# Reordering weight splitting and softmax normalisation within the per-group attention schedule

A Trainium2 kernel in raw Bass, reviewed for correctness before it was run.

## The reference

~~~python
import numpy as np
import jax
import jax.numpy as jnp
def _softmax(x, axis=-1):
    return jax.nn.softmax(x, axis=axis)
def _gelu(x):
    return jax.nn.gelu(x, approximate=True)
def _silu(x):
    return jax.nn.silu(x)
def _sigmoid(x):
    return jax.nn.sigmoid(x)
def _layernorm(x, axis=-1, eps=1e-05):
    m = jnp.mean(x, axis=axis, keepdims=True)
    v = jnp.var(x, axis=axis, keepdims=True)
    return (x - m) / jnp.sqrt(v + eps)
def _scatter_add(tgt, idx, src, axis=0):
    return tgt.at[idx].add(src)
def _segment_sum(src, seg, n):
    return jax.ops.segment_sum(src, seg, n)
kernel_name = 'mk_xattn_ffn_d2_seqx_r4_3d3673'
def setup_inputs(seed: int=0):
    np.random.seed(seed)
    _w = jnp.asarray
    def _rec_inputs():
        import jax
        import jax.numpy as jnp
        _rk = jax.random.key(seed)
        x = 7.22e-05 + 1 * jax.random.normal(jax.random.fold_in(_rk, 1), (4, 512, 512), jnp.float32)
        _lenS = 512 - jax.random.randint(jax.random.fold_in(_rk, 7), (4,), 0, max(1, 512 // 4) + 1, jnp.int32)
        _lenS2 = 512 - jax.random.randint(jax.random.fold_in(_rk, 8), (4,), 0, max(1, 512 // 4) + 1, jnp.int32)
        _ctx_1024P = jax.random.normal(jax.random.fold_in(_rk, 11), (4, 16, 256), jnp.float32)
        _ctx_1024c = jax.random.dirichlet(jax.random.fold_in(_rk, 511), 0.3 * jnp.ones((16,), jnp.float32), (4, 512))
        _ctx_1024t = jnp.einsum('bsk,bkd->bsd', _ctx_1024c, _ctx_1024P)
        _ctx_1024t = _ctx_1024t * jax.lax.rsqrt(jnp.mean(jnp.square(_ctx_1024t)) + 1e-12) * 0.953939
        ctx_1024 = 2.81802e-05 + 1.00001 * (_ctx_1024t + 0.3 * jax.random.normal(jax.random.fold_in(_rk, 611), (4, 512, 256), jnp.float32))
        _validS = jnp.arange(512)[None, :] < _lenS[:, None]
        _validS2 = jnp.arange(512)[None, :] < _lenS2[:, None]
        _causal = jnp.tril(jnp.ones((512, 512), dtype=bool))
        mask_BxS2_bf1 = jnp.ones((4, 512), dtype=bool)
        return (x, ctx_1024, mask_BxS2_bf1)
    x, ctx_1024, mask_BxS2_bf1 = _rec_inputs()
    def _L0_xattn_setup():
        import jax, jax.numpy as jnp
        import numpy as np
        key = jax.random.key(seed)
        ks = jax.random.split(key, 6)
        B, L, N, C, D = (8, 128, 512, 256, 128)
        return {'teacher_logits': jax.random.normal(ks[0], (B, L, N), dtype=jnp.float32), 'teacher_features': jax.random.normal(ks[1], (B, N, C), dtype=jnp.float32), 'Wq': jax.random.normal(ks[2], (D, C), dtype=jnp.float32) * (1.0 / np.sqrt(C)), 'bq': jnp.zeros((D,), dtype=jnp.float32), 'Wk': jax.random.normal(ks[3], (D, C), dtype=jnp.float32) * (1.0 / np.sqrt(C)), 'bk': jnp.zeros((D,), dtype=jnp.float32)}
    _L0_xattn_all = _L0_xattn_setup()
    _L0_xattn_in = {k: v for k, v in _L0_xattn_all.items() if k in ('Wq', 'bq', 'Wk', 'bk')}
    del _L0_xattn_all
    def _L0_ffn_setup():
        import jax, jax.numpy as jnp
        import numpy as np
        B, S, D_IN, D_OUT = (4, 512, 512, 512)
        EPS = 1e-10
        key = jax.random.key(seed)
        kx, kw, kb = jax.random.split(key, 3)
        x = jax.random.normal(kx, (B, S, D_IN), dtype=jnp.float32)
        weight = jax.random.normal(kw, (D_OUT, D_IN), dtype=jnp.float32) * 0.02
        bias = jax.random.normal(kb, (D_OUT,), dtype=jnp.float32) * 0.02
        return {'x': x, 'weight': weight, 'bias': bias}
    _L0_ffn_all = _L0_ffn_setup()
    _L0_ffn_in = {k: v for k, v in _L0_ffn_all.items() if k in ('weight', 'bias')}
    del _L0_ffn_all
    def _L1_xattn_setup():
        import jax, jax.numpy as jnp
        import numpy as np
        N_HEADS = 16
        N_KV_HEADS = 8
        HEAD_DIM = 128
        D_TEXT = 512
        D_VISION = 256
        GROUPS = N_HEADS // N_KV_HEADS
        key = jax.random.key(seed)
        ks = jax.random.split(key, 6)
        B, T_text, T_vis = (4, 512, 144)
        text_hidden = jax.random.normal(ks[0], (B, T_text, D_TEXT), dtype=jnp.float32)
        vision_tokens = jax.random.normal(ks[1], (B, T_vis, D_VISION), dtype=jnp.float32)
        vision_mask = jnp.ones((B, T_vis), dtype=bool)
        s = 0.02
        Wq = jax.random.normal(ks[2], (D_TEXT, N_HEADS * HEAD_DIM), dtype=jnp.float32) * s
        Wk = jax.random.normal(ks[3], (D_VISION, N_KV_HEADS * HEAD_DIM), dtype=jnp.float32) * s
        Wv = jax.random.normal(ks[4], (D_VISION, N_KV_HEADS * HEAD_DIM), dtype=jnp.float32) * s
        Wo = jax.random.normal(ks[5], (N_HEADS * HEAD_DIM, D_TEXT), dtype=jnp.float32) * s
        return {'text_hidden': text_hidden, 'vision_tokens': vision_tokens, 'vision_mask': vision_mask, 'Wq': Wq, 'Wk': Wk, 'Wv': Wv, 'Wo': Wo}
    _L1_xattn_all = _L1_xattn_setup()
    _L1_xattn_in = {k: v for k, v in _L1_xattn_all.items() if k in ('Wq', 'Wk', 'Wv', 'Wo')}
    del _L1_xattn_all
    def _L1_ffn_setup():
        import jax, jax.numpy as jnp
        import numpy as np
        def _sparsify_2to4(h):
            B, S, I = h.shape
            g = h.reshape(B, S, I // 4, 4)
            a = jnp.abs(g)
            _, idx = jax.lax.top_k(a, 2)
            pos = jnp.arange(4)
            mask = (pos == idx[..., 0:1]) | (pos == idx[..., 1:2])
            return (g * mask.astype(g.dtype)).reshape(B, S, I)
        key = jax.random.key(seed)
        k1, k2, k3, k4 = jax.random.split(key, 4)
        B, S, H, I = (4, 512, 512, 2048)
        x = jax.random.normal(k1, (B, S, H), dtype=jnp.float32)
        w_gate = jax.random.normal(k2, (H, I), dtype=jnp.float32) / np.sqrt(H)
        w_up = jax.random.normal(k3, (H, I), dtype=jnp.float32) / np.sqrt(H)
        w_down = jax.random.normal(k4, (I, H), dtype=jnp.float32) / np.sqrt(I)
        return {'x': x, 'w_gate': w_gate, 'w_up': w_up, 'w_down': w_down}
    _L1_ffn_all = _L1_ffn_setup()
    _L1_ffn_in = {k: v for k, v in _L1_ffn_all.items() if k in ('w_gate', 'w_up', 'w_down')}
    del _L1_ffn_all
    return {'x': x, 'ctx_1024': ctx_1024, 'mask_BxS2_bf1': mask_BxS2_bf1, 'L0_xattn_Wq': _L0_xattn_in['Wq'], 'L0_xattn_bq': _L0_xattn_in['bq'], 'L0_xattn_Wk': _L0_xattn_in['Wk'], 'L0_xattn_bk': _L0_xattn_in['bk'], 'L0_ffn_weight': _L0_ffn_in['weight'], 'L0_ffn_bias': _L0_ffn_in['bias'], 'L1_xattn_Wq': _L1_xattn_in['Wq'], 'L1_xattn_Wk': _L1_xattn_in['Wk'], 'L1_xattn_Wv': _L1_xattn_in['Wv'], 'L1_xattn_Wo': _L1_xattn_in['Wo'], 'L1_ffn_w_gate': _L1_ffn_in['w_gate'], 'L1_ffn_w_up': _L1_ffn_in['w_up'], 'L1_ffn_w_down': _L1_ffn_in['w_down']}
def reference(x, ctx_1024, mask_BxS2_bf1, L0_xattn_Wq, L0_xattn_bq, L0_xattn_Wk, L0_xattn_bk, L0_ffn_weight, L0_ffn_bias, L1_xattn_Wq, L1_xattn_Wk, L1_xattn_Wv, L1_xattn_Wo, L1_ffn_w_gate, L1_ffn_w_up, L1_ffn_w_down):
    import jax
    import jax.numpy as jnp
    def _L0_xattn_ref(teacher_logits, teacher_features, Wq, bq, Wk, bk):
        import jax, jax.numpy as jnp
        import numpy as np
        query = jnp.einsum('bnc,dc->bnd', teacher_features, Wq) + bq
        key = jnp.einsum('bnc,dc->bnd', teacher_features, Wk) + bk
        energy = jnp.einsum('bnd,bmd->bnm', query, key)
        attention = jax.nn.softmax(energy, axis=-1)
        x_m = jnp.einsum('bln,bmn->blm', teacher_logits, attention)
        return x_m
    def _L0_ffn_ref(x, weight, bias):
        import jax, jax.numpy as jnp
        import numpy as np
        B, S, D_IN, D_OUT = (4, 512, 512, 512)
        EPS = 1e-10
        scale = jnp.mean(jnp.abs(weight))
        w_t = jnp.clip(jnp.round(weight / (scale + EPS)), -1.0, 1.0)
        w_ste = weight + jax.lax.stop_gradient(w_t * scale - weight)
        return jnp.einsum('bsi,oi->bso', x, w_ste) + bias
    def _L1_xattn_ref(text_hidden, vision_tokens, vision_mask, Wq, Wk, Wv, Wo):
        import jax, jax.numpy as jnp
        import numpy as np
        N_HEADS = 16
        N_KV_HEADS = 8
        HEAD_DIM = 128
        D_TEXT = 512
        D_VISION = 256
        GROUPS = N_HEADS // N_KV_HEADS
        B, T_text, _ = text_hidden.shape
        T_vis = vision_tokens.shape[1]
        scale = jnp.float32(np.sqrt(HEAD_DIM))
        q = (text_hidden @ Wq).reshape(B, T_text, N_HEADS, HEAD_DIM).transpose(0, 2, 1, 3)
        k = (vision_tokens @ Wk).reshape(B, T_vis, N_KV_HEADS, HEAD_DIM).transpose(0, 2, 1, 3)
        v = (vision_tokens @ Wv).reshape(B, T_vis, N_KV_HEADS, HEAD_DIM).transpose(0, 2, 1, 3)
        k = jnp.repeat(k, GROUPS, axis=1)
        v = jnp.repeat(v, GROUPS, axis=1)
        scores = jnp.einsum('bhtd,bhsd->bhts', q, k) / scale
        mask = vision_mask[:, None, None, :]
        scores = jnp.where(mask, scores, -jnp.inf)
        attn = jax.nn.softmax(scores, axis=-1)
        attn = jnp.nan_to_num(attn, nan=0.0)
        out = jnp.einsum('bhts,bhsd->bhtd', attn, v)
        out = out.transpose(0, 2, 1, 3).reshape(B, T_text, N_HEADS * HEAD_DIM)
        return out @ Wo
    def _L1_ffn_ref(x, w_gate, w_up, w_down):
        import jax, jax.numpy as jnp
        import numpy as np
        def _sparsify_2to4(h):
            B, S, I = h.shape
            g = h.reshape(B, S, I // 4, 4)
            a = jnp.abs(g)
            _, idx = jax.lax.top_k(a, 2)
            pos = jnp.arange(4)
            mask = (pos == idx[..., 0:1]) | (pos == idx[..., 1:2])
            return (g * mask.astype(g.dtype)).reshape(B, S, I)
        h = jax.nn.silu(jnp.einsum('bsh,hi->bsi', x, w_gate)) * jnp.einsum('bsh,hi->bsi', x, w_up)
        h_sparse = _sparsify_2to4(h)
        return jnp.einsum('bsi,ih->bsh', h_sparse, w_down)
    x = x + _L0_xattn_ref(_layernorm(x, axis=-1), ctx_1024, L0_xattn_Wq, L0_xattn_bq, L0_xattn_Wk, L0_xattn_bk)
    x = x + _L0_ffn_ref(_layernorm(x, axis=-1), L0_ffn_weight, L0_ffn_bias)
    x = x + _L1_xattn_ref(_layernorm(x, axis=-1), ctx_1024, mask_BxS2_bf1, L1_xattn_Wq, L1_xattn_Wk, L1_xattn_Wv, L1_xattn_Wo)
    x = x + _L1_ffn_ref(_layernorm(x, axis=-1), L1_ffn_w_gate, L1_ffn_w_up, L1_ffn_w_down)
    return x
_drawn_inputs = setup_inputs
def setup_inputs(seed=0):
    import zlib
    import numpy as np
    out = dict(_drawn_inputs(seed))
    spreads = {'L0_xattn_bq': (0.0, 0.1), 'L0_xattn_bk': (0.0, 0.8)}
    factors = {'L1_xattn_Wq': 5.242, 'L1_xattn_Wk': 5.288}
    for name, (base, spread) in spreads.items():
        noise = np.random.default_rng([zlib.crc32(name.encode()), seed]).standard_normal(out[name].shape)
        drawn = base * np.exp(spread * noise) if base else spread * noise
        out[name] = jnp.asarray(drawn.astype(out[name].dtype))
    for name, factor in factors.items():
        out[name] = (out[name] * factor).astype(out[name].dtype)
    return out
~~~

## The kernel before

This version passed the check below.

Parts that the change does not touch are left out, as marked.

~~~python
from contextlib import ExitStack
import concourse.bass as bass
from concourse import mybir
F32 = mybir.dt.float32
F32R = mybir.dt.float32r
BF16 = mybir.dt.bfloat16
U8 = mybir.dt.uint8
ALU = mybir.AluOpType
ACT = mybir.ActivationFunctionType
AX_X = mybir.AxisListType.X
P = 128
B, S, D, C = 4, 512, 512, 256
NT = S // P
KD, KC = D // P, C // P
GROUPS, HPG, DH = 8, 2, 128
HIDDEN, CHUNK = 2048, 512
CHUNKS, NR = HIDDEN // CHUNK, 4
PAIRS = B // 2
LN_EPS = 1e-5
TERNARY_EPS = 1e-10
SCORE_SCALE = float(DH) ** -0.5
MASKED = 3e38
MIN_START = 3.4e38
AREA = 92 * 256
def norm(b):
    return [("LN_STATS", b), ("LN", b)]
def scores(b, h):
    s, n = [("S", b, h, i) for i in range(NT)], [("RS", h, b, i) for i in range(NT)]
    return [s[0], s[1], s[2], n[0]], [s[3], n[1]], [n[2]], [n[3]]
def weave(b, h, g0, g1, g2, g3, g4):
    t, v = [("T", b, h, j) for j in range(NT)], [("PV", b, h, j) for j in range(NT)]
    return [t[0], t[1], *g0, v[0], t[2], *g1, v[1], t[3], *g2, v[2], *g3, v[3], *g4]
def first_layers_order():
    def ct(b):
        return [("CT", b, c) for c in range(KC)]
    def e(b):
        s, n = [("E", b, i) for i in range(NT)], [("RS", b, b, i) for i in range(NT)]
        return [s[0], s[1], s[2], n[0], s[3], n[1], n[2], n[3]]
    at = [[("AT", b, j) for j in range(NT)] for b in (0, 1)]
    xt = [[("XT", b, j) for j in range(KD)] for b in (0, 1)]
    xm = [[("XM", b, i) for i in range(NT)] for b in (0, 1)]
    fc = [[("FC", b, i) for i in range(NT)] for b in (0, 1)]
    s0, s1, s2, s3 = scores(0, 0)
    return [
        ("NO_MASK",), *ct(0), ("K0", 0), ("Q0", 0), *ct(1), *e(0), ("K0", 1), ("Q0", 1), *norm(0), ("SPLIT_W0",),
        *e(1), *at[0], *xt[0], *norm(1),
        xm[0][0], *at[1][0:2], xm[0][1], *at[1][2:4], xm[0][2], *xt[1][0:2], xm[0][3], *xt[1][2:4],
        xm[1][0], ("LN_STATS", 0), xm[1][1], ("LN", 0), ("ADD_BIAS", 0), xm[1][2], *xt[0][0:2], xm[1][3], *xt[0][2:4],
        ("LN_STATS", 1), fc[0][0], ("LN", 1), ("ADD_BIAS", 1), fc[0][1], *xt[1][0:2], fc[0][2], *xt[1][2:4], fc[0][3],
        fc[1][0], ("LN_STATS", 0), fc[1][1], ("LN", 0), ("MASK",), fc[1][2], *xt[0][0:2], fc[1][3],
        *load_qkv(), *xt[0][2:4], ("K", 0), ("LN_STATS", 1), ("VT", 0), ("Q", 0, 0), ("LN", 1), ("TV", 0), ("Q", 0, 1),
        *s0, *xt[1][0:2], *s1, *xt[1][2:4], *s2, *s3,
    ]
def load_qkv():
    return [("WK",), ("WV",), ("WQ", 0), ("WQ", 1)]
def head(b, h, s, n, g0, g1, g2, g3, g4):
    t, v = [("T", b, h, j) for j in range(NT)], [("PV", b, h, j) for j in range(NT)]
    return [t[0], s[0], t[1], s[1], *g0, v[0], t[2], n[0], s[2], *g1, v[1], t[3], n[1], s[3], *g2, v[2], n[2], *g3, v[3], n[3], *g4]
def tiles(b, h):
    return [("S", b, h, i) for i in range(NT)], [("RS", h, b, i) for i in range(NT)]
def group_order(first, last):
    y = [[("Y", b, i) for i in range(NT)] for b in (0, 1)]
    yp = [[]] * NT if first else [[t] for t in y[1]]
    o = head(0, 0, *tiles(0, 1), [], [("K", 1)], [("VT", 1)], [("Q", 1, 0)], [("TV", 1), *yp[0]])
    o += head(0, 1, *tiles(1, 0), [], yp[1], yp[2], [("Q", 1, 1)], [*yp[3], ("WO", 0), ("WO", 1)])
    if not last:
        k, v, q0, q1 = load_qkv()
        o += head(1, 0, *tiles(1, 1), [k], [v, y[0][0]], [q0, y[0][1]], [q1, ("K", 0)], [("Q", 0, 0)])
        o += head(1, 1, *tiles(0, 0), [], [("VT", 0)], [y[0][2]], [("Q", 0, 1)], [("TV", 0), y[0][3]])
        return o
    a0, a1, a2, a3 = scores(1, 1)
    piece = [("WP", p) for p in range(6)]
    xt = [[("XT", b, j) for j in range(KD)] for b in (0, 1)]
    gu = [("GU", 0, r) for r in range(NR)]
    o += weave(1, 0, a0, [*a1, y[0][0], *a2], [*a3, y[0][1]], [piece[0], y[0][2]], [y[0][3], ("LN_STATS", 0)])
    o += weave(1, 1, [("LN", 0)], [piece[1]], [xt[0][0]], xt[0][1:3], [piece[2], xt[0][3]])
    o += [*y[1], piece[3], gu[0], ("LN_STATS", 1), ("LN", 1), *piece[4:], gu[1], *xt[1][0:2], gu[2], ("CMP", 0, 1),
          *xt[1][2:4], gu[3], ("CMP", 0, 2), ("KEEP", 0)]
    return o
def mlp_order(first, last):
    o = []
    for b in (0, 1):
        gu = [("GU", b, r) for r in range(NR)]
        if b or not first:
            o += [gu[0], *([("HALVES", 0)] if b else []), gu[1], gu[2], ("CMP", b, 1), gu[3], ("CMP", b, 2), ("KEEP", b)]
    piece = [[]] * 6 if last else [[("WP", p)] for p in range(6)]
    dn = [[("DN", b, i) for i in range(NT)] for b in (0, 1)]
    o += [("HALVES", 1), *piece[0], *piece[1], *piece[2], *dn[0], *piece[3], *dn[1], *piece[4], *piece[5]]
    return o
MOVES = {
    "NO_MASK": {"step": 1}, "MASK": {"step": 2}, "ADD_BIAS": {"step": 1},
    "LN_STATS": {"step": NT, "stat": 1, "rstd": 2}, "LN": {"xn": NT},
    "SPLIT_W0": {"hi": 1, "w": 1}, "WK": {"hi": 1, "w": 1, "qkv": 48}, "WV": {"hi": 1, "w": 1},
    "WQ": {"hi": 1, "w": 1},
    "CT": {"t": 1, "hi": 1}, "XT": {"t": 1, "hi": 1}, "AT": {"t": 1, "hi": 1}, "T": {"t": 1, "hi": 1},
    "TV": {"t": 1, "hi": 1}, "K0": {"pj": 1, "hi": 1}, "Q0": {"pj": 1, "hi": 1}, "K": {"pj": 1, "hi": 1},
    "Q": {"pj": 1, "hi": 1}, "VT": {"pj": 1}, "E": {"s": 1, "exp": 1}, "S": {"s": 1, "exp": 1},
    "RS": {"rs": 1, "norm": 1}, "XM": {"z": 1}, "FC": {"z": 1}, "Y": {"y": 1},
    "GU": {"gu": 1, "sg": 1, "ab": 1}, "KEEP": {"kept": NR, "step": 7}, "HALVES": {"hi": NR, "hs": NR},
    "DN": {"yf": 1},
}
def moves(e):
    if e[0] == "PV":
        return {"o": 1, "hi": 1} if e[3] == NT - 1 else {}
    if e[0] == "WO":
        return {"hi": 1, "w": 1, "wol": 16 * (e[1] == 0)}
    if e[0] == "CMP":
        return {"step": (1, 3)[e[2] - 1]}
    if e[0] == "WP":
        return {"fw": 1, "hi": 1, f"piece{e[1] % 3}": 16}
    return MOVES[e[0]]
def total_moves(order):
    out = {}
    for e in order:
        for k, v in moves(e).items():
            out[k] = out.get(k, 0) + v
    return out
class Counts:
    def __init__(self, eng, used):
        self.eng, self.used = eng, used
        self.n, self.past, self.base = {}, {}, {k: 0 for k in used}
    def step(self, e):
        at = {k: self.n.get(k, 0) for k in moves(e)}
        for k, v in moves(e).items():
            self.n[k] = at[k] + v
        return at
    def value(self, k, n):
        return self.base[k] + n
    def loop(self, reg, per):
        outer = dict(self.base)
        for k in self.used:
            if per.get(k):
                self.base[k] = self.eng.snap(reg * per[k] + self.base[k])
        return outer
    def after_loop(self, outer, per, trips):
        self.base = outer
        for k, v in per.items():
            self.past[k] = self.past.get(k, 0) + v * (trips - 1)
            if k in self.used:
                self.base[k] = self.eng.snap(outer[k] + v * (trips - 1))
PER_GROUP = total_moves(group_order(False, False))
PER_CHUNK = total_moves(mlp_order(False, False))
PER_PAIR = total_moves(first_layers_order() + group_order(True, False) + group_order(False, False) * (GROUPS - 2)
                       + group_order(False, True) + mlp_order(True, False) + mlp_order(False, False) * (CHUNKS - 2)
                       + mlp_order(False, True))
def build(nc, x_in, ctx_in, mask_in, wq0_in, bq0_in, wk0_in, bk0_in, w0_in, b0_in,
          wq_in, wk_in, wv_in, wo_in, wg_in, wu_in, wd_in, out):
    x_rows = x_in.rearrange("(q b) (i p) d -> q p b i d", b=2, p=P)
    out_rows = out.rearrange("(q b) (i p) d -> q p b i d", b=2, p=P)
    ctx_rows = ctx_in.rearrange("(q b) (i p) c -> q p b i c", b=2, p=P)
    mask_rows = mask_in.rearrange("(q b) s -> q b s", b=2)
    wq_cols = wq_in.rearrange("(k p) n -> p k n", p=P)
    wk_cols = wk_in.rearrange("(k p) n -> p k n", p=P)
    wv_cols = wv_in.rearrange("(k p) n -> p k n", p=P)
    wo_rows = wo_in.rearrange("(g h d) n -> g d h n", g=GROUPS, h=HPG)
    wg_cols = wg_in.rearrange("(k p) n -> p k n", p=P)
    wu_cols = wu_in.rearrange("(k p) n -> p k n", p=P)
    wd_rows = wd_in.rearrange("(c j r) n -> c j r n", c=CHUNKS, r=NR)
    with ExitStack() as es:
        def sb(name, shape, dt=F32):
            return es.enter_context(nc.sbuf_tensor(name, shape, dt))
# ... lines 162 to 197 left out
        ctx_t, at = half_views(0, 2, KC, S)
        wq, at = half_views(at, KD, HPG * DH)
        wk, at = half_views(at, KC, DH)
        wv, at = half_views(at, KC, DH)
# ... lines 202 to 231 left out
        bank = [es.enter_context(nc.psum_tensor(f"bank{i}", [P, 512], F32)) for i in range(8)]
        proj_ps, score_ps, tr_ps, o_ps, y_ps = bank[0:2], bank[2:4], bank[4:6], bank[6], bank[7]
        gate_ps, up_ps = bank[2:4], bank[0:2]
        RINGS = {"pj": (0, 1), "s": (2, 3), "t": (4, 5), "o": (6,), "y": (7,), "z": (7, 6, 2, 3), "gu": (0, 1),
                 "yf": (6, 7, 4, 5)}
        def sem(name):
            return es.enter_context(nc.semaphore(name))
        full = {k: sem(f"{k}_full") for k in RINGS}
        taken = {k: sem(f"{k}_taken") for k in RINGS}
        SLOTS = {k: len(v) for k, v in RINGS.items()}
        hi_done, exp_done, rs_done, norm_done = sem("hi_done"), sem("exp_done"), sem("rs_done"), sem("norm_done")
        stats_done, rstd_done, xn_done = sem("stats_done"), sem("rstd_done"), sem("xn_done")
        silu_done, abs_done, kept_done, h_split = sem("silu_done"), sem("abs_done"), sem("kept_done"), sem("h_split")
        w_split, mlp_w_split = sem("w_split"), sem("mlp_w_split")
        x_landed, ctx_landed, mask_landed = [sem("x_landed0"), sem("x_landed1")], sem("ctx_landed"), sem("mask_landed")
        qkv_landed, wo_landed = sem("qkv_landed"), sem("wo_landed")
        mlp_landed = [sem(f"mlp_landed{i}") for i in range(3)]
        stored, setup_landed, setup_done = [sem("stored0"), sem("stored1")], sem("setup_landed"), sem("setup_done")
        ident_done, ternary_done, ternary_step, setup_sum, setup_t, setup_taken, setup_hi, dve_step = (
            sem("ident_done"), sem("ternary_done"), sem("ternary_step"), sem("setup_sum"), sem("setup_t"), sem("setup_taken"),
            sem("setup_hi"), sem("dve_step"))
        def run(eng, cnt, steps):
            with eng.Fori(0, PAIRS) as pair:
                outer = cnt.loop(pair, PER_PAIR)
                steps(first_layers_order() + group_order(True, False), pair)
                with eng.Fori(1, GROUPS - 1) as g:
                    before = cnt.loop(eng.snap(g - 1), PER_GROUP)
                    steps(group_order(False, False), pair)
                cnt.after_loop(before, PER_GROUP, GROUPS - 2)
                steps(group_order(False, True) + mlp_order(True, False), pair)
                with eng.Fori(1, CHUNKS - 1) as c:
                    before = cnt.loop(eng.snap(c - 1), PER_CHUNK)
                    steps(mlp_order(False, False), pair)
                cnt.after_loop(before, PER_CHUNK, CHUNKS - 2)
                steps(mlp_order(False, True), pair)
                assert all(cnt.n[k] + cnt.past.get(k, 0) == v for k, v in PER_PAIR.items())
            cnt.base = outer
        WEIGHTS = ("SPLIT_W0", "WK", "WV", "WQ", "WO", "WP")
        def weight_halves(e):
            op = e[0]
            if op == "SPLIT_W0":
                return w0, w0_t[:, :, :]
            if op == "WK":
                return wk, raw_k
            if op == "WV":
                return wv, raw_v
            if op == "WQ":
                k = slice(2 * e[1], 2 * e[1] + 2)
                return part(wq, k), raw_q[:, k]
            if op == "WO":
                return part(wo, e[1]), raw_o[:, e[1]]
            piece, src = e[1], raw[:, e[1] % 3, :]
            if piece < 4:
                k = 2 * (piece // 2)
                dst = [h.rearrange("p k (r j) -> p k r j", r=NR) for h in part((wg, wu)[piece % 2], slice(k, k + 2))]
                return dst, src.rearrange("p (k j r) -> p k r j", k=2, r=NR)
            k = 2 * (piece - 4)
            return part(wd, slice(k, k + 2)), src.rearrange("p (k n) -> p k n", k=2)
        def part(halves, *ix):
            return [v[(slice(None), *ix)] for v in halves]
        def stand(eng):
            eng.nop(nofuse=True)
        block = es.enter_context(nc.Block())
        @block.sync
        def _(sp):
            sp.dma_start(w0_raw, w0_in.rearrange("(a p) n -> p a n", p=P)).then_inc(setup_landed, 16)
            sp.dma_start(wqk0_raw[:, 0], wq0_in).then_inc(setup_landed, 16)
            sp.dma_start(wqk0_raw[:, 1], wk0_in).then_inc(setup_landed, 16)
            sp.dma_start(bias0[:, :], b0_in.rearrange("(a n) -> a n", a=1).to_broadcast([P, D])).then_inc(setup_landed, 16)
            sp.dma_start(small[:, 6:7], bq0_in.rearrange("(p a) -> p a", a=1)).then_inc(setup_landed, 16)
            sp.dma_start(bk, bk0_in.rearrange("(p a) -> p a", a=1)).then_inc(setup_landed, 16)
            with sp.Fori(0, PAIRS) as pair:
                w_base = sp.snap(pair * PER_PAIR["w"])
                fw_base = sp.snap(pair * PER_PAIR["fw"])
                for b in range(2):
                    sp.wait_ge(stored[b], sp.snap(pair * 16) + 16)
                    stand(sp)
                    sp.dma_start(x[:, b], x_rows[bass.ds(pair, 1)][0][:, b]).then_inc(x_landed[b], 16)
                sp.wait_ge(mlp_w_split, fw_base + 1)
                stand(sp)
                for b in range(2):
                    sp.dma_start(mask_u8[:, b, :], mask_rows[bass.ds(pair, 1), b, :].to_broadcast([P, S]))\
                        .then_inc(mask_landed, 16)
                def load_qkv(g):
                    sp.dma_start(raw_k, wk_cols[:, :, bass.ds(g * DH, DH)]).then_inc(qkv_landed, 16)
                    sp.dma_start(raw_v, wv_cols[:, :, bass.ds(g * DH, DH)]).then_inc(qkv_landed, 16)
                    sp.dma_start(raw_q, wq_cols[:, :, bass.ds(g * (HPG * DH), HPG * DH)]).then_inc(qkv_landed, 16)
                def load_wo(g):
                    sp.dma_start(raw_o, wo_rows[bass.ds(g, 1)][0]).then_inc(wo_landed, 16)
                load_qkv(0)
                load_wo(0)
                with sp.Fori(1, GROUPS) as g:
                    split = sp.snap(g * 6 + w_base)
                    sp.wait_ge(w_split, split)
                    stand(sp)
                    load_qkv(g)
                    sp.wait_ge(w_split, split + 2)
                    stand(sp)
                    load_wo(g)
                def load_piece(piece, c):
                    dst = raw[:, piece % 3, :].rearrange("p (k n) -> p k n", k=2)
                    if piece < 4:
                        src = (wg_cols, wu_cols)[piece % 2][:, 2 * (piece // 2):2 * (piece // 2) + 2,
                                                            bass.ds(c * CHUNK, CHUNK)]
                    else:
                        src = wd_rows[bass.ds(c, 1)][0][:, 2 * (piece - 4):2 * (piece - 4) + 2, :]
                    sp.dma_start(dst, src).then_inc(mlp_landed[piece % 3], 16)
                sp.wait_ge(w_split, w_base + PER_PAIR["w"] + 1)
                stand(sp)
                for piece in range(3):
                    load_piece(piece, 0)
                for piece in range(3, 6):
                    sp.wait_ge(mlp_w_split, fw_base + (piece - 1))
                    stand(sp)
                    load_piece(piece, 0)
                with sp.Fori(1, CHUNKS) as c:
                    split = sp.snap(c * 6 + fw_base)
                    for piece in range(6):
                        sp.wait_ge(mlp_w_split, split + (piece - 1))
                        stand(sp)
                        load_piece(piece, c)
                sums = sp.snap(pair * PER_PAIR["yf"] + (PER_PAIR["yf"] + SLOTS["yf"]))
                for b in range(2):
                    sp.wait_ge(taken["yf"], sums - NT * (1 - b))
                    stand(sp)
                    sp.dma_start(out_rows[bass.ds(pair, 1)][0][:, b], x[:, b]).then_inc(stored[b], 16)
            for b in range(2):
                sp.wait_ge(stored[b], 16 * PAIRS + 16)
        @block.gpsimd
        def _(pool):
            pool.memset(ident[:, :], 0.0).then_inc(ident_done, 1)
            pool.memset(ones[:, :], 1.0).then_inc(ident_done, 1)
            pool.memset(half[:, :], -0.5).then_inc(ident_done, 1)
            pool.wait_ge(ident_done, 3)
            pool.affine_select(out=ident[:, :], in_=ident[:, :], compare_op=ALU.not_equal, fill=1.0, base=0,
                               pattern=[[-1, P]], channel_multiplier=1).then_inc(ident_done, 1)
            cnt = Counts(pool, ("stat", "rstd", "rs", "hi", "hs"))
            def steps(order, pair):
                if order[0][0] == "NO_MASK":
                    pool.wait_ge(h_split, cnt.value("hs", NR))
                    stand(pool)
                    pool.dma_start(ctx_raw, ctx_rows[bass.ds(pair, 1)][0]).then_inc(ctx_landed, 16)
                for e in order:
                    op, at = e[0], cnt.step(e)
                    if op == "LN_STATS":
                        b = e[1]
                        pool.wait_ge(stats_done, cnt.value("stat", at["stat"] + 1))
                        stand(pool)
                        pool.tensor_scalar(rstd[:, b], mv[:, b, :, 1], LN_EPS, None, ALU.add).then_inc(rstd_done, 1)
                        pool.wait_ge(rstd_done, cnt.value("rstd", at["rstd"] + 1))
                        pool.tensor_tensor(rstd[:, b], rstd[:, b], half[:, :], ALU.pow).then_inc(rstd_done, 1)
                    elif op == "RS":
                        u, b, i = e[1:]
                        pool.wait_ge(rs_done, cnt.value("rs", at["rs"] + 1))
                        stand(pool)
                        pool.tensor_scalar(prob[:, u, i, :], prob[:, u, i, :], srec[:, u, i:i + 1],
                                           any_valid[:, b:b + 1], ALU.mult, ALU.mult).then_inc(norm_done, 1)
                    elif op in WEIGHTS:
                        dst, src = weight_halves(e)
                        pool.wait_ge(hi_done, cnt.value("hi", at["hi"] + 1))
                        pool.tensor_tensor(dst[1], src, dst[0].bitcast(F32), ALU.subtract)\
                            .then_inc(mlp_w_split if op == "WP" else w_split, 1)
                    elif op == "HALVES":
                        for r in range(NR):
                            pool.wait_ge(hi_done, cnt.value("hi", at["hi"] + r + 1))
                            pool.tensor_tensor(h_t[1][:, e[1], r], h_f[:, r, :], h_t[0][:, e[1], r].bitcast(F32),
                                               ALU.subtract).then_inc(h_split, 1)
            pool.wait_ge(setup_done, 1)
            run(pool, cnt, steps)
        def three(a, b):
            return ((a[0], b[0]), (a[0], b[1]), (a[1], b[0]))
        @block.tensor
        def _(pe):
            cnt = Counts(pe, ("pj", "s", "t", "o", "y", "z", "gu", "yf", "norm", "xn", "w", "fw", "hs"))
            user = {b: "gu" for b in range(4)} | {b: "yf" for b in range(4, 8)}
            made = {}
            def claim(ring, n):
                at = n % SLOTS[ring]
                for b in (RINGS[ring][at], *([2 + at] if ring == "gu" else [])):
                    if user[b] != ring:
                        pe.wait_ge(taken[user[b]], cnt.value(user[b], cnt.n.get(user[b], 0) + SLOTS[user[b]]))
                        user[b] = ring
                pe.wait_ge(taken[ring], cnt.value(ring, n + 1))
            def ready(ring, n):
                pe.wait_ge(taken[ring], cnt.value(ring, n + 1 + SLOTS[ring]))
            def products(dst, pairs):
                ops = [h for a, b in pairs for h in three(a, b)]
                for i, (w, m) in enumerate(ops):
                    last = nc.tensor.matmul(dst, w, m, start=i == 0, stop=i == len(ops) - 1)
                return last
            xt_b = [[xt[:, k, b] for k in range(2)] for b in range(2)]
            wq0t = [wqk0[:, k, 0] for k in range(2)]
# ... lines 424 to 428 left out
            for j in range(KD):
                if j >= 2:
                    pe.wait_ge(setup_taken, j - 1)
                for i in range(KD):
                    last = nc.tensor.transpose(tr_ps[j % 2][:, i * P:(i + 1) * P], w0_ste[:, i, j * P:(j + 1) * P],
                                               ident[:, :])
                last.then_inc(setup_t, 1)
            for m in range(2):
                for c in range(KC):
                    last = nc.tensor.transpose(score_ps[m][:, c * P:(c + 1) * P], wqk0_raw[:, m, c * P:(c + 1) * P],
                                               ident[:, :])
                last.then_inc(setup_t, 1)
            def transpose4(n, src):
                for i in range(NT):
                    last = nc.tensor.transpose(tr_ps[n % 2][:, i * P:(i + 1) * P], src(i), ident[:, :])
                last.then_inc(full["t"], 1)
            def steps(order, pair):
                for e in order:
# ... lines 447 to 454 left out
                    elif op in ("K0", "Q0"):
                        b = e[1]
                        ready("t", made["ct", b])
                        claim("pj", at["pj"])
                        w = wk0t if op == "K0" else wq0t
                        products(proj_ps[at["pj"] % 2][:, :], [(part(w, c), part(ctx_t, b, c)) for c in range(KC)])\
                            .then_inc(full["pj"], 1)
                        made["q", b, 0] = at["pj"]
                    elif op in ("E", "S"):
                        b, h, i = e[1:] if op == "S" else (e[1], 0, e[2])
                        if i == 0:
                            ready("pj", made["q", b, h])
# ... lines 467 to 473 left out
                    elif op == "XT":
# ... lines 475 to 479 left out
                        made["xt", b] = at["t"]
                    elif op == "RS":
                        made["norm", e[1]] = at["norm"] + 1
                    elif op in ("AT", "T"):
                        u, j = (e[1], e[2]) if op == "AT" else (e[2], e[3])
                        if j == 0:
                            pe.wait_ge(norm_done, cnt.value("norm", made["norm", u]))
# ... lines 487 to 500 left out
                    elif op == "FC":
                        b, i = e[1:]
                        if i == 0:
                            ready("t", made["xt", b])
                            pe.wait_ge(w_split, cnt.value("w", made["w0"] + 1))
                        claim("z", at["z"])
                        products(bank[RINGS["z"][at["z"] % 4]][:, :],
                                 [(part(xt_b[b], j, slice(i * P, (i + 1) * P)), part(w0, j)) for j in range(KD)])\
                            .then_inc(full["z"], 1)
                    elif op in ("WK", "WV", "WQ"):
                        made[op] = at["w"] + 1
                    elif op == "WO":
                        made["wo"] = at["w"] + 1
                    elif op in ("K", "VT", "Q"):
                        b = e[1]
                        if b == 0:
                            pe.wait_ge(w_split, cnt.value("w", made["W" + op[0]] + 1))
                        if op == "Q" and e[2] == 0:
                            ready("t", made["xt", b])
                        claim("pj", at["pj"])
                        made[e] = at["pj"]
                        if op == "Q":
                            h = e[2]
                            args = [(part(wq, k, slice(h * DH, (h + 1) * DH)), part(xt_b[b], k)) for k in range(KD)]
                            made["q", b, h] = at["pj"]
                        else:
                            args = [(part(wk if op == "K" else wv, c), part(ctx_t, b, c)) for c in range(KC)]
                        products(proj_ps[at["pj"] % 2][:, :], args).then_inc(full["pj"], 1)
                    elif op == "TV":
                        ready("pj", made["VT", e[1]])
                        claim("t", at["t"])
                        transpose4(at["t"], lambda i: v_tmp[:, i * P:(i + 1) * P])
                    elif op == "PV":
# ... lines 534 to 538 left out
                        for k, (w, m) in enumerate(ops):
                            last = nc.tensor.matmul(o_ps[:, :], w, m, start=(j, k) == (0, 0), stop=(j, k) == (NT - 1, 2))
                        if j == NT - 1:
                            last.then_inc(full["o"], 1)
                            made["o", b] = at["o"]
                    elif op == "Y":
                        b, i = e[1:]
                        if i == 0:
                            ready("o", made["o", b])
                            pe.wait_ge(w_split, cnt.value("w", made["wo"] + 1))
                        claim("y", at["y"])
                        products(y_ps[:, :], [(part(o_t, b, h, slice(i * P, (i + 1) * P)), part(wo, h))
# ... lines 551 to 576 left out
        def tile_halves(e, t):
# ... lines 578 to 582 left out
            if op == "AT":
                return part(att_t[e[1]], e[2]), src
            if op == "TV":
                return part(v_s, e[1]), src.rearrange("p (i d) -> p i d", d=DH)
            return part(p_t, e[3] % 2), src
        @block.scalar
        def _(act):
# ... lines 590 to 610 left out
            def steps(order, pair):
                for e in order:
                    op, at = e[0], cnt.step(e)
                    waiting = len(scored)
                    if op in ("CT", "XT", "AT", "T", "TV"):
                        dst, src = tile_halves(e, at["t"])
                        act.wait_ge(full["t"], cnt.value("t", at["t"] + 1))
                        nc.scalar.activation(dst[0], src, ACT.Copy).then_inc(hi_done, 1)
                    elif op in ("K0", "Q0"):
                        act.wait_ge(full["pj"], cnt.value("pj", at["pj"] + 1))
                        dst, bias = (k_t[0][:, e[1]], bk) if op == "K0" else (q_t[0][:, e[1], 0], nbq)
                        nc.scalar.activation(dst, proj_ps[at["pj"] % 2][:, :], ACT.Identity, bias=bias)\
                            .then_inc(hi_done, 1)
                    elif op in ("K", "Q"):
                        act.wait_ge(full["pj"], cnt.value("pj", at["pj"] + 1))
                        dst, scale = (k_t[0][:, e[1]], 1.0) if op == "K" else (q_t[0][:, e[1], e[2]], -SCORE_SCALE)
                        nc.scalar.activation(dst, proj_ps[at["pj"] % 2][:, :], ACT.Copy, scale=scale).then_inc(hi_done, 1)
                    elif op in ("E", "S"):
                        exps()
                        scored.append((e[1], e[2], at["s"]) if op == "E" else (e[2], e[3], at["s"]))
                    elif op == "PV" and e[3] == NT - 1:
                        act.wait_ge(full["o"], cnt.value("o", at["o"] + 1))
                        nc.scalar.activation(o_t[0][:, e[1], e[2]], o_ps[:, :], ACT.Copy).then_inc(hi_done, 1)
                    elif op in WEIGHTS:
                        if op == "WK":
                            act.wait_ge(qkv_landed, cnt.value("qkv", at["qkv"] + 48))
                        elif op == "WO" and e[1] == 0:
                            act.wait_ge(wo_landed, cnt.value("wol", at["wol"] + 16))
                            act.wait_ge(full["y"], cnt.value("y", cnt.n.get("y", 0)))
# ... lines 640 to 659 left out
                    if op == "KEEP":
                        made["kept", e[1]] = at["kept"]
                    if waiting and op not in ("E", "S", "RS"):
                        exps()
                exps()
# ... lines 665 to 667 left out
        def _(dve):
            cnt = Counts(dve, ("pj", "s", "t", "o", "y", "z", "yf", "hi", "exp", "rstd", "xn", "sg", "ab", "hs", "step"))
            made = {}
            V = nc.vector
# ... lines 672 to 677 left out
            for b in range(2):
                V.memset(marks[:, 12 + b:13 + b], 0.0).then_inc(stored[b], 16)
            V.memset(marks[:, 10:11], 0.0).then_inc(w_split, 1)
            V.memset(marks[:, 11:12], 0.0).then_inc(mlp_w_split, 1)
            dve.wait_ge(setup_sum, 1)
# ... lines 683 to 699 left out
            for m in range(2):
                dve.wait_ge(setup_hi, m + 1)
                last = V.scalar_tensor_tensor(wqk0[:, 1, m], score_ps[m][:, 0:C].rearrange("p (c n) -> p c n", c=KC),
                                              (-1.0, 1.0)[m], wqk0[:, 0, m].bitcast(F32), ALU.mult, ALU.subtract)
            last.then_inc(setup_done, 1)
            dve.wait_ge(setup_done, 1)
            def steps(order, pair):
                for e in order:
# ... lines 708 to 718 left out
                    elif op == "LN_STATS":
                        b = e[1]
                        if ("x", b) not in made:
                            dve.wait_ge(x_landed[b], dve.snap(pair * 16) + 16)
                        else:
                            ring, n = made["x", b]
                            dve.wait_ge(taken[ring], cnt.value(ring, n + 1 + SLOTS[ring]))
                        for i in range(NT):
                            V.bn_stats(bn[:, b, i, :], x[:, b, i, :]).then_inc(dve_step, 1)
                        for i in range(NT):
                            dve.wait_ge(dve_step, cnt.value("step", at["step"] + i + 1))
                            stand(dve)
                            last = V.bn_aggr(mv[:, b, i, :], bn[:, b, i, :])
                        last.then_inc(stats_done, 1)
                        made["rstd", b] = at["rstd"] + 2
                    elif op == "LN":
# ... lines 735 to 739 left out
                    elif op == "ADD_BIAS":
                        b = e[1]
                        dve.wait_ge(xn_done, cnt.value("xn", cnt.n["xn"]))
                        for i in range(NT):
                            last = V.tensor_tensor(x[:, b, i, :], x[:, b, i, :], bias0[:, :], ALU.add)
                        last.then_inc(dve_step, 1)
                        made["biased", b] = at["step"] + 1
                    elif op in ("CT", "XT", "AT", "T", "TV"):
                        dst, src = tile_halves(e, at["t"])
                        low(dst, src, at["hi"], taken["t"])
                    elif op in ("K0", "Q0"):
                        dst, bias = (part(k_t, e[1]), bk) if op == "K0" else (part(q_t, e[1], 0), nbq)
                        dve.wait_ge(hi_done, cnt.value("hi", at["hi"] + 1))
                        V.scalar_tensor_tensor(dst[1], proj_ps[at["pj"] % 2][:, :], bias, dst[0].bitcast(F32),
# ... lines 754 to 756 left out
                    elif op == "Q":
                        dst = part(q_t, e[1], e[2])
                        dve.wait_ge(hi_done, cnt.value("hi", at["hi"] + 1))
                        V.scalar_tensor_tensor(dst[1], proj_ps[at["pj"] % 2][:, :], -SCORE_SCALE, dst[0].bitcast(F32),
                                               ALU.mult, ALU.subtract).then_inc(taken["pj"], 1)
                    elif op == "VT":
                        dve.wait_ge(full["pj"], cnt.value("pj", at["pj"] + 1))
                        V.tensor_copy(v_tmp[:, :], proj_ps[at["pj"] % 2][:, :]).then_inc(taken["pj"], 1)
                    elif op in ("E", "S"):
                        b, u, i = (e[1], e[1], e[2]) if op == "E" else e[1:]
                        made["exp", u, i] = at["exp"] + 1
                        dve.wait_ge(full["s"], cnt.value("s", at["s"] + 1))
                        stand(dve)
                        V.tensor_tensor_reduce(out=prob[:, u, i, :], in0=score_ps[at["s"] % 2][:, :],
                                               in1=mask_add[:, b, :], scale=1.0, scalar=MIN_START, op0=ALU.add,
                                               op1=ALU.min, accum_out=smin[:, u, i:i + 1]).then_inc(taken["s"], 1)
                    elif op == "RS":
                        u, b, i = e[1:]
                        dve.wait_ge(exp_done, cnt.value("exp", made["exp", u, i]))
# ... lines 776 to 836 left out
_INS = ["x", "ctx_1024", "mask_BxS2_bf1", "L0_xattn_Wq", "L0_xattn_bq", "L0_xattn_Wk", "L0_xattn_bk", "L0_ffn_weight",
        "L0_ffn_bias", "L1_xattn_Wq", "L1_xattn_Wk", "L1_xattn_Wv", "L1_xattn_Wo", "L1_ffn_w_gate", "L1_ffn_w_up",
        "L1_ffn_w_down"]
def kernel(**inputs):
# ... lines 841 to 845 left out
    for name in _INS:
# ... lines 847 to 850 left out
        args.append(nc.dram_tensor(f"in_{name}", a.shape, mybir.dt.from_np(a.dtype), kind="ExternalInput").ap())
    out = nc.dram_tensor("out", (B, S, D), F32, kind="ExternalOutput").ap()
# ... lines 853 to 856 left out
~~~

## The change

The change respaces the work inside each key/value group of the second attention layer. The next group's key and value weights are split into high and low halves at the end of the first head, and the query weights at the start of the third, so the projections that need them find them ready. The last two softmax normalisations of the next head move ahead of the remaining PV products, so its transposes wait less. The sync engine's wait before reloading the output-projection weights is renumbered for the new order of splits.

~~~diff
--- before.py
+++ after.py
@@ -52,22 +52,23 @@
         *s0, *xt[1][0:2], *s1, *xt[1][2:4], *s2, *s3,
     ]
 def load_qkv():
     return [("WK",), ("WV",), ("WQ", 0), ("WQ", 1)]
-def head(b, h, s, n, g0, g1, g2, g3, g4):
+def head(b, h, ahead, g0, g1, g2, g3, g4):
     t, v = [("T", b, h, j) for j in range(NT)], [("PV", b, h, j) for j in range(NT)]
-    return [t[0], s[0], t[1], s[1], *g0, v[0], t[2], n[0], s[2], *g1, v[1], t[3], n[1], s[3], *g2, v[2], n[2], *g3, v[3], n[3], *g4]
-def tiles(b, h):
-    return [("S", b, h, i) for i in range(NT)], [("RS", h, b, i) for i in range(NT)]
+    s, n = [("S", *ahead, i) for i in range(NT)], [("RS", ahead[1], ahead[0], i) for i in range(NT)]
+    return [t[0], s[0], t[1], s[1], *g0, v[0], t[2], n[0], s[2], *g1, v[1], t[3], n[1], s[3], *g2, n[2], v[2], n[3],
+            *g3, v[3], *g4]
 def group_order(first, last):
     y = [[("Y", b, i) for i in range(NT)] for b in (0, 1)]
     yp = [[]] * NT if first else [[t] for t in y[1]]
-    o = head(0, 0, *tiles(0, 1), [], [("K", 1)], [("VT", 1)], [("Q", 1, 0)], [("TV", 1), *yp[0]])
-    o += head(0, 1, *tiles(1, 0), [], yp[1], yp[2], [("Q", 1, 1)], [*yp[3], ("WO", 0), ("WO", 1)])
+    k, v, q0, q1 = load_qkv()
+    wkv, wq = ([], []) if last else ([k, v], [q0, q1])
+    o = head(0, 0, (0, 1), [], [("K", 1)], [("VT", 1)], [("Q", 1, 0)], [("TV", 1), *yp[0], *wkv])
+    o += head(0, 1, (1, 0), [], yp[1], yp[2], [("Q", 1, 1)], [*yp[3], ("WO", 0), ("WO", 1)])
     if not last:
-        k, v, q0, q1 = load_qkv()
-        o += head(1, 0, *tiles(1, 1), [k], [v, y[0][0]], [q0, y[0][1]], [q1, ("K", 0)], [("Q", 0, 0)])
-        o += head(1, 1, *tiles(0, 0), [], [("VT", 0)], [y[0][2]], [("Q", 0, 1)], [("TV", 0), y[0][3]])
+        o += head(1, 0, (1, 1), wq, [("K", 0)], [y[0][0]], [("Q", 0, 0)], [y[0][1]])
+        o += head(1, 1, (0, 0), [], [("VT", 0)], [y[0][2]], [("Q", 0, 1)], [("TV", 0), y[0][3]])
         return o
     a0, a1, a2, a3 = scores(1, 1)
     piece = [("WP", p) for p in range(6)]
     xt = [[("XT", b, j) for j in range(KD)] for b in (0, 1)]
@@ -324,9 +325,9 @@
                     split = sp.snap(g * 6 + w_base)
                     sp.wait_ge(w_split, split)
                     stand(sp)
                     load_qkv(g)
-                    sp.wait_ge(w_split, split + 2)
+                    sp.wait_ge(w_split, split + 4)
                     stand(sp)
                     load_wo(g)
                 def load_piece(piece, c):
                     dst = raw[:, piece % 3, :].rearrange("p (k n) -> p k n", k=2)
~~~

## The check

The check is the build for the chip, then a run in the instruction-level simulator with its race detector on. The run must end, and the outputs must be finite and agree with the reference within bounds. The ways it can end:

A. it passes
B. a data race: two accesses to the same memory (SBUF, PSUM or DRAM) that nothing orders, a PSUM bank conflict among them
C. a semaphore race: a wait that different increments can meet, or an increment or clear that is not ordered with a wait and can change what the wait sees
D. deadlock or hang: instructions wait on each other for ever, whether the build finds the cycle, the simulator stops, or the run times out
E. NaN or inf turns up in an output or on the way
F. wrong values: finite, but they differ from the reference by more than the check allows
G. a read of memory that was never written or still holds another tile's data, or an access out of bounds
H. the build refuses the kernel: no space, an operand or instruction that the hardware rules do not allow, or a check of the builder such as low-precision accumulation
I. the chip stops the program with an error

## The review, before the run

All engines walk one event list, so a moved event can break three things: a count fixed by position, a buffer overwritten before its last reader, or an event that waits on a later one.

**`w_split` against the sync engine.** The counter holds 1 from the memset, 2 after SPLIT_W0, and 6 after the first WK, WV, WQ0, WQ1.
- A non-last group now emits WK, WV, WO0, WO1, WQ0, WQ1, so group 0 gives 7, 8, 9, 10, 11, 12.
- `load_qkv(1)` waits for 6, the previous WQ1. `load_qkv(2)` waits for 12, again a WQ1, so raw_k, raw_v and raw_q have been read by both engines.
- `sp.wait_ge(w_split, split + 4)` at g=1 is 10, which is WO1 of group 0. The old `+ 2` would now match WV, and the edit accounts for that.
- Only g=1..7 reload, so the awaited WO always belongs to groups 0..6, all with the six-event order.
- The total per pair is still 1+4+7·6+2=49. For pair 1, g=1, split is 55 and WO1 lands at 59.

**PE waits on `w_split`.**
- `made["wo"]` is 9 after group 0, so Y(1,0) in the first loop trip waits for 10; each later trip adds 6.
- After the loop it is 15 with base +30, giving 46. Group 6 ends at 48 with two WQ events after WO1, so 46 is right. The last group's own WO gives 50.
- Inside the loop K 0 waits for 13, VT 0 for 14 and Q(0,*) for 18. These match the new sequence.

**Overwriting `wk` and `wv` earlier.** Their last readers, K 1 and VT 1, sit in g1 and g2 of head(0,0). The splits sit in g4.
- ScalarE has already waited on `full["pj"]` for K 1 and Q(1,0), and on `full["t"]` for TV 1. PE issues Q(1,0) and TV 1 after VT 1, so VT 1 has finished.
- GpSimd writes the low halves only after `hi_done`, so it inherits that order.

**Overwriting `wq` earlier.** The last reader is Q(1,1) in g3 of head(0,1). ScalarE waits on its `full["pj"]` before reaching WQ in head(1,0).

**`k_t` and `q_t`.** K 0 and Q(0,0) still follow S(0,1) of head(0,0) and still precede S(0,0) in head(1,1). K comes before Q, so `ready("pj", made["q", b, h])` also covers K.

**Moved RS events.** This place deserves the least trust, because ScalarE emits exponentials late: `if waiting and op not in ("E", "S", "RS")`.
- The tail is s[3], g2, n[2], v[2], n[3]. The worst case is an empty g2, as in head(0,1) of the first group. There n[2] does not flush, but v[2] does, before DVE needs that exponential for n[3].
- n[2] needs the exponential of s[2], flushed by g1 or v[1]. No wait cycle forms.
- RS events keep their order i=0..3, so `made["norm", u]` still names the last one before the next T.
- `prob`, `srec` and `smin` alternate on u. Rewriting a u requires a score matmul that PE issues after the T reads of that u.

**Deadlock through loads.** WK(g+1) in group g needs `load_qkv(g+1)`, released by WQ1 in group g−1 or in the first layers. WO(g+1) needs `load_wo(g+1)`, released by WO1 of group g. Each release precedes its use.

**Rings and banks.** The pj order is unchanged: K1, VT1, Q10, Q11, K0, Q00, VT0, Q01. The t count stays at 18 per group, so slot parity holds through the loop. Y stays in order on one bank, with a claim before each use. High and low readers of a PSUM bank remain serialised by `hi_done`.

**Lists, shapes and numerics.** `("S", *ahead, i)` and `("RS", ahead[1], ahead[0], i)` reproduce the former tuples. The last group gets empty `wkv` and `wq`, so it splits only WO0 and WO1 and the total per pair stays 49. Arithmetic, operands and dtypes are untouched, and no new uninitialised read appears. The remaining risk lies in the omitted lines.

Chances: A 91%, B 3%, C 1%, D 2%, E 0.5%, F 1.5%, G 0.5%, H 0.4%, I 0.1%.
Forecast: A

## The result

The version passed the check.

## Which parts matter

Each of these was run through the same check:

- the change without its part at lines 328 to 328 (from `sp.wait_ge(w_split, split + 2)`) of the kernel before: failed with a data race ("RaceCondition: Single-core race (core 0) / READ(raw) without proper synchronization with prior op WRITE(raw) that updates wo_landed to 32, but this READ only waited on wo_landed >= 16. The prior op is SDMA packets on HWDGE queue of SP (qSPDynamicHW) engines 0,1,2,3,4,5,6,7,8,9,10,11,12,13,14,15 (#17 on engine 0). / Prior Instruction I-129 :  SP DMACopy out=[dt.float32@raw_set+1536:[[3072, 128], [512, 2], [1, 512]], R64[SP_bcreg0_lo:SP_bcreg0_hi]] in=[dt.float32@in_L1_xattn_Wo_set:R[SP_tmp_127][[512, 128], [65536, 2], [1, 512]], R64[SP_bcreg0_lo:SP_bcreg0")

## Why

The version passed. Every engine but the sync engine walks the same event list, so what has to follow the reordering by hand is any wait written with a fixed offset into that order; the overwrites have to be checked as well.

**`raw_o` and `w_split`.** This is the place a run decides. The DVE memset sets `w_split` to 1, SPLIT_W0 makes it 2, and the first WK, WV, WQ0 and WQ1 make it 6. Group 0 now splits WK, WV, WO0, WO1, WQ0, WQ1 and reaches 7 to 12 in that order. In trip g=1 the sync engine has `split` = 6, so `sp.wait_ge(w_split, split + 4)` waits for 10, which is WO1. GpSimd increments only after reading the source, and it starts only after ScalarE's `hi_done`, so 10 means both engines have finished with `raw_o`.

In the old order WO0 and WO1 were 7 and 8, so `split + 2` was correct there. With the new order and the old offset, the wait is met by WV. The run without that part failed with a data race: a READ of `raw` "only waited on wo_landed >= 16" against a WRITE that updates it to 32. `load_wo(0)` gives 16 and `load_wo(1)` gives 32, so this is trip g=1 of the first pair refilling `raw_o` under the splits of group 0. The message does not show which of the two engines was reading.

**Upper limit of that wait.** In sync order `load_wo(1)` in trip g=1 comes before `load_qkv(2)` in trip g=2. An offset of 7 would wait for group 1's WK, which needs `load_qkv(2)`, so the sync engine would wait on its own later load. Not run.

**Reloading and PE waits.** `load_qkv(g)` waits for `split`. That is 6 at g=1 and 12 at g=2, and WQ1 is still the last event of its set, so this line needed no edit. PE takes its targets from `made[...] = at["w"] + 1`, so they follow the list. WO1 of group 0 gives 9, and Y waits for 10.

**Overwriting `wk` and `wv`.** The group's last readers, K 1 and VT 1, sit in g1 and g2 of `head(0, 0, ...)`; `wkv` closes g4, after `("TV", 1)`. ScalarE waits on `full["t"]` for TV 1, and PE reaches TV 1 only after `ready("pj", made["VT", e[1]])`. Placing WV ahead of VT 1 would let the split replace weights that VT 1 still needs. Not run.

**Overwriting `wq`.** The last reader, Q(1,1), is in the second head. ScalarE waits on its `full["pj"]` before it reaches WQ in g0 of the third.

**Earlier normalisations.** ScalarE does not flush exponentials on RS: `if waiting and op not in ("E", "S", "RS")`. The order s[3], n[2], v[2], n[3] keeps a flushing event, v[2], before n[3], even where g2 is empty. PE records `made["norm", e[1]]` from the last RS, and i still runs 0 to 3. Such an event is not needed everywhere: `e(b)` in `first_layers_order` has only RS events between s[3] and n[3], and ScalarE flushes at the event after them.

**What stays open.** The moves of WK, WV, WQ and RS were not run without their own parts, so their safety rests on the pass and on reading. The bodies of `exps` and of part of RS are among the omitted lines. No timing is shown, so the gain from the new order is unproven.

## On a chip

The check counts a PSUM bank conflict as a data race and the run reported none, but that is the simulator's finding, not a chip's. The Trainium skill's page "PSUM — Partial Sum Buffer" says the hardware raises an error and may return wrong data when two engines meet in one bank and quadrant; in the lines shown, the two readers of a bank are ordered by `hi_done`. Whether the new order is faster on a chip rests on nothing shown.

## The review in hindsight

The forecast of A was right. The deciding step was numbering `w_split` through group 0 as 7 to 12 and matching the sync engine's wait to WO1 at 10. The review also said "The old `+ 2` would now match WV, and the edit accounts for that", and the run without that part failed with a race on `raw`, as that sentence implies. Its opening, "All engines walk one event list", leaves out the sync engine, whose wait is the one that had to be renumbered.

It ranked the moved RS events as deserving the least trust. No run tests those separately, so that ranking is neither confirmed nor refuted. On the loads it said "Each release precedes its use", which covers the chosen offset, but it did not work out how far the offset could grow before the sync engine waits on its own later load.

## What to carry to other kernels

When events that bump one counter are reordered, recheck every wait that uses a literal offset into that order, and renumber it where its event has moved, even on an engine that does not walk the list. Here the run with the old offset raced on the staging buffer although the count per group was unchanged. Work out which event meets each wait, not only whether the totals agree. Targets computed from the shared list follow a reorder by themselves, so the hand-written ones come first. A moved event that overwrites a buffer must still be checked against that buffer's last reader.
